# A change to a kernel

A Trainium2 kernel in Tile for eight cores. Each change is traced through the code before it is run; then its result is given, and at the end why.

## The inputs

From the reference program:

~~~python
kernel_name = 'mk_xattn_ffn_d1_seqx_r8_9951dc'
~~~

The reference program's inputs, by name, type and shape, before any split over the cores:

~~~text
x: bfloat16 [32, 64, 128]
ctx_1024: bfloat16 [32, 64, 128]
L0_xattn_w_q: bfloat16 [128, 128]
L0_xattn_w_k: bfloat16 [128, 128]
L0_xattn_w_v: bfloat16 [128, 128]
L0_ffn_shared_w1: bfloat16 [512, 128]
L0_ffn_shared_w2: bfloat16 [128, 512]
L0_ffn_experts_w1: bfloat16 [8, 512, 128]
L0_ffn_experts_w2: bfloat16 [8, 128, 512]
L0_ffn_gate_w: bfloat16 [8, 128]
~~~

## The kernel

This version passes the check below.

~~~python
import concourse.bass as bass
from concourse import mybir
from concourse.libnrt import CoreAddress, get_dma_mask_from_physical, logical_to_physical_core_id
BF = mybir.dt.bfloat16
F32 = mybir.dt.float32
U32 = mybir.dt.uint32
ALU = mybir.AluOpType
ACT = mybir.ActivationFunctionType
AX = mybir.AxisListType
ENG = mybir.EngineType
def input_shard_spec():
    eight = ("core_a", "core_b", "hbm")
    return {"x": (eight, None, None), "ctx_1024": (eight, None, None)}
def kernel(tc, ins, outs):
    nc = tc.nc
    P, D, T, E, H, HT = 128, 128, 2, 8, 512, 4
    out = outs[0]
    x_d = ins["x"][:, :, :].rearrange("b s d -> (b s) d").rearrange("(t p) d -> p t d", p=P)
    c_d = ins["ctx_1024"][:, :, :].rearrange("b s d -> (b s) d").rearrange("(t p) d -> p t d", p=P)
    with tc.sbuf_pool(name="sb", bufs=1) as sb, tc.sbuf_pool(name="work", bufs=3) as wk, \
            tc.manual_schedule(engines={ENG.PE, ENG.Activation, ENG.DVE, ENG.Pool, ENG.SP}):
        def t_(shape, dt, name):
            return sb.tile(shape, dt, name=name)
        fps_cm = tc.psum_pool(name="fps", bufs=1)
        fps = fps_cm.__enter__()
        def front(name, shape, dt=F32):
            return fps.tile(shape, dt, name=name, tag="f", bufs=7)
        X = t_([P, T, D], BF, "X")
        cT = t_([P, 1, T * P], BF, "cT")
        wq = t_([P, D], BF, "wq")
        wkk = t_([P, D], BF, "wkk")
        wv = t_([P, D], BF, "wv")
        gw = t_([E, D], BF, "gw")
        w1s = t_([P, 1, H], BF, "w1s")
        w2s = t_([P, HT, D], BF, "w2s")
        w1d = ins["L0_ffn_experts_w1"][:, :, :].rearrange("e h d -> (e h) d")
        w2d = ins["L0_ffn_experts_w2"][:, :, :].rearrange("e d h -> (e d) h")
        G = 4
        w1T = [t_([P, 1, G * H], BF, f"w1T{g}") for g in range(E // G)]
        w2T = [t_([P, HT, G * D], BF, f"w2T{g}") for g in range(E // G)]
        ident = t_([P, P], BF, "ident")
        cen = t_([P, P], BF, "cen")
        mask = t_([P, P], BF, "mask")
        iota = t_([P, E], F32, "iota")
        eps1 = t_([P, 1], F32, "eps1")
        junk = t_([P, 256], BF, "junk")
        NEG = -1e30
        nc.sync.dma_start(out=X[:], in_=x_d)
        nc.sync.dma_start(out=wq[:], in_=ins["L0_xattn_w_q"][:, :])
        nc.sync.dma_start_transpose(out=cT[:], in_=ins["ctx_1024"][:, :, :].rearrange("b s d -> (b s) d"))
        nc.gpsimd.dma_start(out=wkk[:], in_=ins["L0_xattn_w_k"][:, :])
        nc.scalar.preload_act_table_set("natural_log_exp_and_others")
        nc.sync.dma_start_transpose(out=w1s[:], in_=ins["L0_ffn_shared_w1"][:, :])
        nc.sync.dma_start_transpose(out=w1T[0][:], in_=w1d[0:G * H, :])
        nc.sync.dma_start_transpose(out=w2s[:], in_=ins["L0_ffn_shared_w2"][:, :])
        nc.sync.dma_start_transpose(out=w2T[0][:], in_=w2d[0:G * D, :])
        nc.sync.dma_start_transpose(out=w1T[1][:], in_=w1d[G * H:2 * G * H, :])
        nc.sync.dma_start_transpose(out=w2T[1][:], in_=w2d[G * D:2 * G * D, :])
        nc.vector.memset(junk[:], 0.0)
        nc.vector.memset(ident[:], 0.0)
        nc.vector.memset(eps1[:], 1e-5 * D)
        nc.vector.memset(mask[:], 0.0)
        nc.gpsimd.affine_select(out=ident[:], in_=ident[:], compare_op=ALU.not_equal, fill=1.0, base=0, pattern=[[-1, P]], channel_multiplier=1)
        nc.gpsimd.dma_start(out=wv[:], in_=ins["L0_xattn_w_v"][:, :])
        nc.gpsimd.affine_select(out=mask[:], in_=mask[:], compare_op=ALU.is_ge, fill=NEG, base=0, pattern=[[-1, P]], channel_multiplier=1)
        nc.gpsimd.memset(mask[64:128, 0:64], NEG)
        nc.gpsimd.dma_start(out=gw[:], in_=ins["L0_ffn_gate_w"][:, :])
        nc.gpsimd.iota(iota[:], pattern=[[1, E]], base=0, channel_multiplier=0, allow_small_or_imprecise_dtypes=True)
        nc.vector.tensor_scalar_add(cen[:], ident[:], -1.0 / D)
        xtp = front("xtp", [P, T, P], BF)
        dum = fps.tile([P, 512], F32, name="dum", tag="d", bufs=1)
        def spin(n, w=P):
            for _ in range(n):
                nc.tensor.matmul(dum[:, 0:w], lhsT=junk[:, 0:P], rhs=junk[:, 0:w], start=True, stop=True)
        def stats(st, mv, src):
            nc.vector.bn_stats(out=st, in_=src)
            nc.vector.bn_aggr(out=mv, in_=st)
        st1 = t_([P, T, 6], F32, "st1")
        mv1 = t_([P, T, 2], F32, "mv1")
        rs = t_([P, T], F32, "rs")
        lnv = t_([P, T], F32, "lnv")
        wqc = t_([P, P], BF, "wqc")
        xT = t_([P, T, P], BF, "xT")
        qT = t_([P, T, P], BF, "qT")
        kT = t_([P, T, P], BF, "kT")
        V = t_([P, T, P], BF, "V")
        spin(6, 256)
        wqcp = front("wqcp", [P, P])
        ktp = [front(f"ktp{t}", [P, P]) for t in range(T)]
        qtp = [front(f"qtp{t}", [P, P]) for t in range(T)]
        S0 = front("S0", [P, P])
        for t in range(T):
            nc.tensor.transpose(xtp[:, t, :], X[:, t, :], ident[:])
        nc.tensor.matmul(wqcp[:], lhsT=cen[:], rhs=wq[:], start=True, stop=True)
        nc.tensor.matmul(S0[:], lhsT=ident[:], rhs=mask[:], start=True, stop=False)
        for t in range(T):
            nc.vector.bn_stats(out=st1[:, t, :], in_=X[:, t, :])
        nc.vector.tensor_copy(xT[:, 0, :], xtp[:, 0, :])
        for t in range(T):
            nc.vector.bn_aggr(out=mv1[:, t, :], in_=st1[:, t, :])
        nc.scalar.copy(wqc[:], wqcp[:])
        nc.scalar.copy(xT[:, 1, :], xtp[:, 1, :])
        nc.scalar.activation(lnv[:], mv1[:, :, 1], ACT.Ln, bias=eps1[:], scale=float(D))
        S1 = front("S1", [P, P])
        S = [S0, S1]
        vp = front("vp", [P, T, P])
        nc.tensor.matmul(ktp[0][:], lhsT=wkk[:], rhs=cT[:, 0, 0:P], start=True, stop=True)
        nc.tensor.matmul(qtp[0][:], lhsT=wqc[:], rhs=xT[:, 0, :], start=True, stop=True)
        nc.tensor.matmul(ktp[1][:], lhsT=wkk[:], rhs=cT[:, 0, P:2 * P], start=True, stop=True)
        nc.tensor.matmul(qtp[1][:], lhsT=wqc[:], rhs=xT[:, 1, :], start=True, stop=True)
        for t in range(T):
            nc.vector.tensor_copy(kT[:, t, :], ktp[t][:])
            nc.scalar.copy(qT[:, t, :], qtp[t][:])
            if t == 0:
                nc.scalar.activation(rs[:], lnv[:], ACT.Exp, scale=-0.5)
        nrs = t_([P, T], F32, "nrs")
        nc.vector.tensor_scalar_mul(nrs[:], rs[:], -1.0)
        nc.tensor.matmul(S0[:], lhsT=qT[:, 0, :], rhs=kT[:, 0, :], start=False, stop=True)
        nc.tensor.matmul(S1[:], lhsT=ident[:], rhs=mask[:], start=True, stop=False)
        nc.tensor.matmul(S1[:], lhsT=qT[:, 1, :], rhs=kT[:, 1, :], start=False, stop=True)
        for t in range(T):
            nc.tensor.matmul(vp[:, t, :], lhsT=cT[:, 0, t * P:(t + 1) * P], rhs=wv[:], start=True, stop=True)
        spin(5)
        nmr = t_([P, T], F32, "nmr")
        pr = t_([P, T, P], BF, "pr")
        sm = t_([P, T], F32, "sm")
        low = t_([P, P], F32, "low")
        for t in range(T):
            nc.vector.tensor_scalar(low[:], S[t][:], nrs[:, t:t + 1], 3e38, ALU.mult, ALU.min, accum_out=nmr[:, t:t + 1])
        nc.scalar.activation(pr[:, 0, :], S[0][:], ACT.Exp, bias=nmr[:, 0:1], scale=rs[:, 0:1], accum_out=sm[:, 0:1])
        nc.scalar.copy(V[:], vp[:])
        nc.scalar.activation(pr[:, 1, :], S[1][:], ACT.Exp, bias=nmr[:, 1:2], scale=rs[:, 1:2], accum_out=sm[:, 1:2])
        ri = t_([P, T], F32, "ri")
        smb = t_([P, 1], BF, "smb")
        e2 = t_([P, 1], F32, "e2")
        dg = t_([P, P], BF, "dg")
        pT = t_([P, T, P], BF, "pT")
        x2 = t_([P, T, P], F32, "x2")
        st2 = t_([P, T, 6], F32, "st2")
        mv2 = t_([P, T, 2], F32, "mv2")
        r2 = t_([P, T], F32, "r2")
        xn = t_([P, T, P], BF, "xn")
        xnT = t_([P, T, P], BF, "xnT")
        ptp = [front(f"ptp{t}", [P, P], BF) for t in range(T)]
        op1 = front("op1", [P, P])
        gwp = front("gwp", [P, E], BF)
        z0 = front("z0", [P, P])
        gT = t_([P, E], BF, "gT")
        nc.tensor.transpose(ptp[0][:], pr[:, 0, :], ident[:])
        nc.vector.tensor_scalar_mul(dg[:], ident[:], sm[:, 0:1])
        nc.vector.tensor_copy(pT[:, 0, :], ptp[0][:])
        nc.tensor.transpose(gwp[:], gw[:], ident[0:E, 0:E])
        nc.scalar.copy(gT[:], gwp[:])
        spin(1)
        nc.tensor.matmul(z0[:], lhsT=dg[:], rhs=X[:, 0, :], start=True, stop=False)
        spin(1)
        nc.tensor.matmul(z0[:], lhsT=pT[:, 0, :], rhs=V[:, 0, :], start=False, stop=True)
        nc.tensor.transpose(ptp[1][:], pr[:, 1, :], ident[:])
        nc.scalar.copy(pT[:, 1, :], ptp[1][:])
        nc.vector.tensor_copy(smb[:], sm[:, 0:1])
        nc.vector.tensor_scalar(e2[:], smb[:], smb[:], 1e-5, ALU.mult, ALU.mult)
        nc.vector.reciprocal(ri[:, 0:1], smb[:])
        spin(5)
        nc.tensor.matmul(op1[:], lhsT=pT[:, 1, :], rhs=V[:, 1, :], start=True, stop=True)
        spin(7)
        fps_cm.__exit__(None, None, None)
        stats(st2[:, 0, :], mv2[:, 0, :], z0[:])
        nc.vector.reciprocal(ri[:, 1:2], sm[:, 1:2])
        nc.vector.tensor_scalar_mul(x2[:, 0, :], z0[:], ri[:, 0:1])
        nc.vector.scalar_tensor_tensor(x2[:, 1, :], op1[:], ri[:, 1:2], X[:, 1, :], ALU.mult, ALU.add)
        mhalf = t_([P, 1], F32, "mhalf")
        ve = t_([P, 1], F32, "ve")
        euler = t_([P, 1], F32, "euler")
        nc.gpsimd.memset(mhalf[:], -0.5)
        nc.gpsimd.memset(euler[:], 2.718281828459045)
        nc.scalar.activation(lnv[:, 0:1], mv2[:, 0, 1:2], ACT.Ln, bias=e2[:])
        nc.scalar.activation(r2[:, 0:1], lnv[:, 0:1], ACT.Exp, scale=-0.5)
        nc.scalar.preload_act_table_set("silu_and_others")
        nc.vector.tensor_scalar(xn[:, 0, :], z0[:], mv2[:, 0, 0:1], r2[:, 0:1], ALU.subtract, ALU.mult)
        nc.vector.bn_stats(out=st2[:, 1, :], in_=x2[:, 1, :])
        nc.vector.bn_aggr(out=mv2[:, 1, :], in_=st2[:, 1, :])
        nc.vector.tensor_scalar_add(ve[:], mv2[:, 1, 1:2], 1e-5)
        nc.gpsimd.tensor_tensor(r2[:, 1:2], ve[:], mhalf[:], op=ALU.pow)
        every = [[t_([P // 2, 4, 2, D], BF, f"every{t}{g}") for g in range(2)] for t in range(T)]
        with tc.psum_pool(name="ps", bufs=1) as ps:
            def big(name, shape, dt=F32):
                return ps.tile(shape, dt, name=name, tag="h", bufs=3)
            def small(name, shape, dt=F32):
                return ps.tile(shape, dt, name=name, tag="a", bufs=2)
            xnp0 = small("xnp0", [P, P], BF)
            nc.tensor.transpose(xnp0[:], xn[:, 0, :], ident[:])
            h_of = {i: big(f"h{i}", [P, 2, HT, P]) for i in range(2)}
            for k in range(HT):
                nc.tensor.matmul(h_of[1][:, 1, k, :], lhsT=junk[:, 0:P], rhs=junk[:, 0:P], start=True, stop=True)
            nc.vector.tensor_copy(xnT[:, 0, :], xnp0[:])
            nc.vector.tensor_scalar(xn[:, 1, :], x2[:, 1, :], mv2[:, 1, 0:1], r2[:, 1:2], ALU.subtract, ALU.mult)
            lgp = [None, None]
            def logits(t):
                lgp[t] = small(f"lgp{t}", [P, E])
                nc.tensor.matmul(lgp[t][:], lhsT=xnT[:, t, :], rhs=gT[:], start=True, stop=True)
            m8 = t_([P, T, 8], F32, "m8")
            i8 = t_([P, T, 8], U32, "i8")
            idf = t_([P, T, 2], F32, "idf")
            df = t_([P, T], F32, "df")
            ex = t_([P, T], F32, "ex")
            ex1 = t_([P, T], F32, "ex1")
            ga = t_([P, T, 2, E], F32, "ga")
            gs = t_([P, T, E], F32, "gs")
            gates = t_([P, T, E], F32, "gates")
            lg = t_([P, T, E], F32, "lg")
            def route_lg(t):
                nc.vector.tensor_copy(lg[:, t, :], lgp[t][:])
            def route_a(t):
                nc.vector.tensor_tensor(df[:, t:t + 1], m8[:, t, 1:2], m8[:, t, 0:1], op=ALU.subtract)
                nc.vector.max_index(i8[:, t, :], m8[:, t, :], lg[:, t, :])
            def route_exp(t):
                nc.gpsimd.tensor_tensor(ex[:, t:t + 1], euler[:], df[:, t:t + 1], op=ALU.pow)
            def route_hot(t):
                eng = nc.vector if t == 0 else nc.gpsimd
                eng.tensor_copy(idf[:, t, :], i8[:, t, 0:2])
                for k in range(2):
                    eng.tensor_scalar(ga[:, t, k, :], iota[:], idf[:, t, k:k + 1], None, ALU.is_equal)
            def route_b(t):
                nc.vector.tensor_scalar_add(ex1[:, t:t + 1], ex[:, t:t + 1], 1.0)
                nc.vector.scalar_tensor_tensor(gs[:, t, :], ga[:, t, 1, :], ex[:, t:t + 1], ga[:, t, 0, :], ALU.mult, ALU.add)
                nc.vector.reciprocal(ex1[:, t:t + 1], ex1[:, t:t + 1])
                nc.vector.tensor_scalar_mul(gates[:, t, :], gs[:, t, :], ex1[:, t:t + 1])
            groups = [[(0, -1)], [(0, 0), (0, 1)], [(0, 2), (0, 3)], [(1, -1), (1, 0)], [(1, 1), (1, 2)],
                      [(1, 3)], [(0, 4), (0, 5)], [(0, 6), (0, 7)], [(1, 4), (1, 5)], [(1, 6)], [(1, 7)]]
            acc = t_([P, T, D], F32, "acc")
            y = [t_([P, D], BF, f"y{t}") for t in range(T)]
            s_of, o_of = {}, {}
            n = len(groups)
            def up(i, only=None):
                if i not in h_of:
                    h_of[i] = big(f"h{i}", [P, 2, HT, P])
                h = h_of[i]
                for j, (t, e) in enumerate(groups[i]):
                    if only is not None and j != only:
                        continue
                    for k in range(HT):
                        if e < 0:
                            w = w1s[:, 0, k * P:(k + 1) * P]
                        else:
                            o = (e % G) * H + k * P
                            w = w1T[e // G][:, 0, o:o + P]
                        nc.tensor.matmul(h[:, j, k, :], lhsT=w, rhs=xnT[:, t, :], start=True, stop=True)
            def silu(i):
                m = len(groups[i])
                s = wk.tile([P, 2, HT, P], BF, name=f"s{i}", tag="s")
                nc.scalar.activation(s[:, 0:m], h_of[i][:, 0:m], ACT.Silu)
                s_of[i] = s
            def down(i):
                m = len(groups[i])
                if i == n - 3:
                    o = [small(f"o{i}a", [P, D])[:], big(f"o{i}b", [P, D])[:]]
                elif i == n - 1:
                    o = [big(f"o{i}", [P, D])[:]]
                else:
                    ot = small(f"o{i}", [P, 2, D])
                    o = [ot[:, j, :] for j in range(m)]
                for j, (t, e) in enumerate(groups[i]):
                    for k in range(HT):
                        if e < 0:
                            w = w2s[:, k, :]
                        else:
                            w = w2T[e // G][:, k, (e % G) * D:(e % G + 1) * D]
                        nc.tensor.matmul(o[j], lhsT=s_of[i][:, j, k, :], rhs=w, start=(k == 0), stop=(k == HT - 1))
                o_of[i] = o
            def fold(i, only=None):
                for j, (t, e) in enumerate(groups[i]):
                    if only is not None and j != only:
                        continue
                    o = o_of[i][j]
                    a = acc[:, t, :]
                    if e < 0:
                        nc.vector.tensor_add(a, o, x2[:, t, :])
                    else:
                        nc.vector.scalar_tensor_tensor(y[t][:] if e == E - 1 else a, o, gates[:, t, e:e + 1], a, ALU.mult, ALU.add)
            xnp1 = small("xnp1", [P, P], BF)
            seen = t_([P, 1], F32, "seen")
            up(0)
            silu(0)
            up(1)
            silu(1)
            logits(0)
            route_lg(0)
            up(2, 0)
            nc.tensor.transpose(xnp1[:], xn[:, 1, :], ident[:])
            up(2, 1)
            nc.vector.max(m8[:, 0, :], lg[:, 0, :])
            nc.vector.tensor_copy(xnT[:, 1, :], xnp1[:])
            route_a(0)
            route_exp(0)
            silu(2)
            down(0)
            logits(1)
            route_lg(1)
            route_hot(0)
            fold(0)
            route_b(0)
            for i in range(n):
                if i > 0:
                    down(i)
                if i + 3 < n:
                    up(i + 3)
                    silu(i + 3)
                if i == 3:
                    route_b(1)
                if i == n - 1:
                    nc.vector.tensor_copy(seen[:], o_of[i][0][:, 0:1])
                if i == 1:
                    nc.vector.max(m8[:, 1, :], lg[:, 1, :])
                    fold(i, 0)
                    route_a(1)
                    route_exp(1)
                    route_hot(1)
                    fold(i, 1)
                elif i > 1:
                    fold(i)
            out_v = out[:, :, :].rearrange("b s d -> (b s) d").rearrange("(g r t a b) d -> t g a r (b d)", g=2, r=4, t=T, b=2)
            with tc.collective(replica_groups=[list(range(8))], shared_outs=[e[:] for es in every for e in es], sems=2 * T) as cc:
                for arm in tc.SwitchCoreId([ENG.Pool, ENG.SP], n=128):
                    me = arm.logical % 8
                    here = int(arm) % 128
                    def core(r):
                        return logical_to_physical_core_id(arm.logical - me + r, arm.node_id_4)
                    to = CoreAddress.from_physical(core(0))
                    engines = get_dma_mask_from_physical(here, core(0))
                    g = me // 4
                    for t in range(T):
                        sem = cc.sems[2 * t + g].sem
                        pieces = [([y[t][p:p + 1, :]], [bass.Dst(every[t][g][p // 2:p // 2 + 1, me % 4, p % 2, :], rid=to.rid, pnc=to.pnc, write_sem=sem)]) for p in range(P)]
                        cc.remote_dma_fused([bass.RemoteDMATransfer(dma_engine_mask=engines, pieces=pieces)])
                    if me == 0:
                        for t in range(T):
                            for g in range(2):
                                n_in = sum(get_dma_mask_from_physical(core(4 * g + r), here).bit_count() for r in range(4))
                                cc.wait_inc(cc.sems[2 * t + g], n_in, acquire=[every[t][g][:]])
                                eng = nc.gpsimd if g == 1 else nc.sync
                                eng.dma_start(out=out_v[t, g], in_=every[t][g][:].rearrange("a r b d -> a r (b d)"))
~~~

## The check

Each version is built for the chip and then run in the instruction-level simulator with its race detector on. The run must end, and the outputs must be finite and agree with the reference within bounds. A version can fail by a data race, a semaphore race, a deadlock, NaN or inf, wrong values, a read of memory that it has not written, or a refusal by the build. The simulator fills memory that was never written with NaN and refuses most reads of bytes that still belong to an earlier tile. Tile gives a tile its slot at its first write; tiles of one tag take their slots in the order in which the code first writes them, while other ready work may be reordered; a deadlock over slots is found when the kernel is built.

## Change 1, to the kernel above

~~~diff
--- before.py
+++ after.py
@@ -215,18 +215,19 @@
                 nc.vector.max_index(i8[:, t, :], m8[:, t, :], lg[:, t, :])
             def route_exp(t):
                 nc.gpsimd.tensor_tensor(ex[:, t:t + 1], euler[:], df[:, t:t + 1], op=ALU.pow)
+                nc.gpsimd.tensor_scalar_add(ex1[:, t:t + 1], ex[:, t:t + 1], 1.0)
             def route_hot(t):
                 eng = nc.vector if t == 0 else nc.gpsimd
                 eng.tensor_copy(idf[:, t, :], i8[:, t, 0:2])
                 for k in range(2):
                     eng.tensor_scalar(ga[:, t, k, :], iota[:], idf[:, t, k:k + 1], None, ALU.is_equal)
             def route_b(t):
-                nc.vector.tensor_scalar_add(ex1[:, t:t + 1], ex[:, t:t + 1], 1.0)
+                nc.vector.reciprocal(ex1[:, t:t + 1], ex1[:, t:t + 1])
                 nc.vector.scalar_tensor_tensor(gs[:, t, :], ga[:, t, 1, :], ex[:, t:t + 1], ga[:, t, 0, :], ALU.mult, ALU.add)
-                nc.vector.reciprocal(ex1[:, t:t + 1], ex1[:, t:t + 1])
+            def route_c(t):
                 nc.vector.tensor_scalar_mul(gates[:, t, :], gs[:, t, :], ex1[:, t:t + 1])
-            groups = [[(0, -1)], [(0, 0), (0, 1)], [(0, 2), (0, 3)], [(1, -1), (1, 0)], [(1, 1), (1, 2)],
-                      [(1, 3)], [(0, 4), (0, 5)], [(0, 6), (0, 7)], [(1, 4), (1, 5)], [(1, 6)], [(1, 7)]]
+            groups = [[(0, -1)], [(0, 0), (0, 1)], [(0, 2), (1, -1)], [(0, 3), (1, 0)], [(1, 1), (1, 2)], [(1, 3)],
+                      [(0, 4), (1, 4)], [(0, 5), (0, 6)], [(0, 7), (1, 5)], [(1, 6)], [(1, 7)]]
             acc = t_([P, T, D], F32, "acc")
             y = [t_([P, D], BF, f"y{t}") for t in range(T)]
             s_of, o_of = {}, {}
@@ -254,7 +255,7 @@
                 m = len(groups[i])
                 if i == n - 3:
                     o = [small(f"o{i}a", [P, D])[:], big(f"o{i}b", [P, D])[:]]
-                elif i == n - 1:
+                elif i > n - 3:
                     o = [big(f"o{i}", [P, D])[:]]
                 else:
                     ot = small(f"o{i}", [P, 2, D])
@@ -287,36 +288,37 @@
             route_lg(0)
             up(2, 0)
             nc.tensor.transpose(xnp1[:], xn[:, 1, :], ident[:])
-            up(2, 1)
+            down(0)
             nc.vector.max(m8[:, 0, :], lg[:, 0, :])
             nc.vector.tensor_copy(xnT[:, 1, :], xnp1[:])
             route_a(0)
             route_exp(0)
+            up(2, 1)
             silu(2)
-            down(0)
             logits(1)
             route_lg(1)
             route_hot(0)
+            nc.vector.max(m8[:, 1, :], lg[:, 1, :])
+            route_b(0)
+            route_a(1)
             fold(0)
-            route_b(0)
+            route_c(0)
+            route_exp(1)
+            route_hot(1)
             for i in range(n):
                 if i > 0:
                     down(i)
                 if i + 3 < n:
                     up(i + 3)
                     silu(i + 3)
-                if i == 3:
-                    route_b(1)
                 if i == n - 1:
                     nc.vector.tensor_copy(seen[:], o_of[i][0][:, 0:1])
-                if i == 1:
-                    nc.vector.max(m8[:, 1, :], lg[:, 1, :])
+                if i == 2:
                     fold(i, 0)
-                    route_a(1)
-                    route_exp(1)
-                    route_hot(1)
+                    route_b(1)
                     fold(i, 1)
-                elif i > 1:
+                    route_c(1)
+                elif i > 0:
                     fold(i)
             out_v = out[:, :, :].rearrange("b s d -> (b s) d").rearrange("(g r t a b) d -> t g a r (b d)", g=2, r=4, t=T, b=2)
             with tc.collective(replica_groups=[list(range(8))], shared_outs=[e[:] for es in every for e in es], sems=2 * T) as cc:
~~~

### Trace

1. The diff in order.
 - `route_exp` gains `nc.gpsimd.tensor_scalar_add(ex1[:, t:t + 1], ex[:, t:t + 1], 1.0)`, touching `ex` and `ex1` in SBUF on Pool.
 - `route_b` loses the DVE add and keeps the reciprocal and the `gs` op. The `gates` multiply moves to the new `route_c`.
 - `groups` is regrouped; it has 11 entries as before.
 - `down`: `elif i > n - 3` sends o9 as well as o10 to tag "h".
 - Prologue: `down(0)` moves before `up(2, 1)`. `max`, `route_a`, `route_exp` and `route_hot` of t=1 move before the loop. `route_c(0)` is added.
 - Loop: `route_b(1)` goes between the two folds of i=2, with `route_c(1)` after them; i=1 takes a plain `fold`.

2. Pool add. A tensor-with-scalar form on Pool already stands in `route_hot(1)`. Its neighbour is the `pow` that writes `ex` on Pool just before. That page warns that consecutive Pool instructions do not order different Q7 cores. Here each partition reads its own partition's value, which the same core wrote, and Tile tracks the dependency as well. The add is legal and its source is written.

3. Does `ex1` have one writer per stage? For t=0 Pool writes `ex1[:, 0:1]` in `route_exp(0)`, the DVE reciprocal rewrites it in place in `route_b(0)`, and `route_c(0)` reads it. For t=1 the same happens on column 1. In code order `route_exp(0)` precedes `route_b(0)`, and `route_exp(1)` in the prologue precedes `route_b(1)` at i=2. The cross-engine edges run over tracked tiles, so Tile places the waits. The value is still 1/(1+ex), computed in fp32. No column is inverted twice, because each `route_b` runs once.

4. Groups by hand. t=0: -1 (group 0), 0 and 1 (1), 2 (2), 3 (3), 4 (6), 5 and 6 (7), 7 (8). t=1: -1 (2), 0 (3), 1 and 2 (4), 3 (5), 4 (6), 5 (8), 6 (9), 7 (10). Every expert appears once for each t.
 The shared entry initialises `acc`: (0,-1) in `fold(0)` comes before (0,0), and (1,-1) in `fold(2, 1)` comes before (1,0) in `fold(3)`.
 Expert 7 writes `y[t]` from `acc`: (0,7) in group 8 follows (0,6) in group 7, and (1,7) in group 10 follows (1,6). The sums are whole.

5. Are gates ready when used? The first t=0 gate is read in `fold(1)`; `route_c(0)` is traced before the loop. The first t=1 gate is read by (1,0) in `fold(3)`; `route_c(1)` is traced at i=2. `fold(2, 1)` is the shared entry and takes `x2`, not a gate. `gs` for t=1 reads `ga[:, 1]`, written by `route_hot(1)` on Pool before the loop. Closed by `route_c(1)` standing at i=2.

6. `up(2, 1)` now means (1,-1), reading `xnT[:, 1, :]`. Is it written first? The lines run `nc.vector.tensor_copy(xnT[:, 1, :], xnp1[:])`, `route_a(0)`, `route_exp(0)`, `up(2, 1)`, so the write precedes the read in the trace and Tile makes PE wait. `up(2, 0)` is (0,2), reading `xnT[:, 0]`, which was written earlier. `silu(2)` follows both, with m = 2, so both halves of h2 are written.

7. Tag "a", two slots of one bank. First writes in code order: xnp0, lgp0, xnp1, o0, lgp1, o1, o2, up to o7, then o8a.
 - xnp1 needs xnp0 freed by the `xnT[:, 0]` copy, which is earlier.
 - o0 needs lgp0 freed by `route_lg(0)`, which stands before `up(2, 0)`.
 - lgp1 needs xnp1 freed by the `xnT[:, 1]` copy, which stands before `logits(1)`.
 - o1 needs lgp1 freed by `route_lg(1)` in the prologue.
 - o2 needs o0 freed by `fold(0)` in the prologue.
 - o3 needs o1: `fold(1)` ends at i=1. The middle trip o5 needs o3, folded at i=3. o8a needs o6, folded at i=6.
 Every release is traced before the write that needs it.

8. Is there a PE/DVE cycle, now that `down(0)` stands before `up(2, 1)`? PE order: `up(2,0)`, transpose xnp1, `down(0)`, `up(2,1)`, `logits(1)`. `down(0)` waits for s0, already queued on ACT, and for lgp0. DVE order: `route_lg(0)`, max 0, `xnT[:, 1]` copy, `route_a(0)`, `route_lg(1)`. The copy needs only the transpose, and `route_lg(1)` needs `logits(1)`, which needs that copy. DVE then meets `route_b(0)`, which waits for Pool's `route_exp(0)`; that waits for `df`, already issued by DVE. `fold(0)` needs o0, earlier on PE. Each wait points backwards, so no cycle exists.

9. Tag "h", three slots of 2·4·128·4 = 4096 bytes, two banks each: six banks, plus two for "a", eight in all. Sizes are unchanged.
 First writes: h1 (junk), h0, h2, h3 and so on to h10 at i=7, then o8b, o9, o10. h3 at i=0 needs a slot freed by `silu(0)` or `silu(1)`. h10 needs h7, released by `silu(7)`, queued at i=4. o8b needs h8 freed by `silu(8)` at i=5. o9 needs h9 freed by `silu(9)` at i=6. o10 needs h10 freed by `silu(10)` at i=7, or o8b freed by `fold(8)`. All come before.

10. Does the o9 branch lose an entry? `o = [big(f"o{i}", [P, D])[:]]` has one element and `groups[9]` is `[(1, 6)]`, `groups[10]` is `[(1, 7)]`. The i = 8 branch gives two elements and `groups[8]` has two. `groups[5]` has one and takes the `ot` branch with m = 1. Indices fit. `seen` reads `o_of[10][0][:, 0:1]`, which is written.

11. Tag "s", bufs 3: s3 at i=0 needs s0, read last by `down(0)` in the prologue. s4 at i=1 follows `down(1)`; s10 at i=7 follows `down(7)`. Single-member groups write and read `s[:, 0:1]` only. No unwritten half is read.

12. PSUM accumulation. In `ot` [P,2,D] two groups share a bank. j=0 finishes all four k before j=1 starts with `start=True`. The Trainium skill's PSUM page says a start clears bits over the bank but not data, so j=0's finished sum survives. The folds follow both groups in the trace, and Tile serialises the two engines within a bank. `fold(2, 0)` and `fold(2, 1)` both come after the whole of `down(2)`.

13. t=1 routing moved ahead: max on `lg[:, 1]` follows `route_lg(1)`; `route_a(1)` follows that max; `route_exp(1)` reads `df[:, 1:2]` and `route_hot(1)` reads `i8[:, 1]`, both written by `route_a(1)`. Distinct columns keep t=0 values intact. The collective tail still finds both `y` tiles finished before it.

14. Weighing: no fault remains. The riskiest new access is `up(2, 1)` reading `xnT[:, 1, :]` with `down(0)` ahead of it on PE; the copy from `xnp1`, placed above `up(2, 1)` and dependent on nothing later, closes it. The forecast is that the change keeps the result and the run ends.

Verdict before the run: it passes the check (chance of passing: 92 in 100).

### Result

The version passed the check.

## Why change 1 passed

A near version read memory that it had not written, or went out of bounds:

~~~text
concourse.bass_interp.WorkerFailure: Worker process crashed during simulation: 1 (exit code 1), 2 (exit code 1), 3 (exit code 1), 4 (exit code 1), 5 (exit code 1), 6 (exit code 1), 7 (exit code 1), 8 (exit code 1)
Worker 1 raised RuntimeError: Attempt to read data for sbuf tensor xnT_226 (id: 48) accessed memory that's uninitialized
(The other workers' errors are in this exception's `raised`, and on stderr.)
~~~

From that version to this one:

~~~diff
--- before.py
+++ after.py
@@ -289,11 +289,11 @@
             up(2, 0)
             nc.tensor.transpose(xnp1[:], xn[:, 1, :], ident[:])
-            up(2, 1)
+            down(0)
             nc.vector.max(m8[:, 0, :], lg[:, 0, :])
             nc.vector.tensor_copy(xnT[:, 1, :], xnp1[:])
             route_a(0)
             route_exp(0)
+            up(2, 1)
             silu(2)
-            down(0)
             logits(1)
             route_lg(1)
~~~

The regrouping turns `groups[2]` from `[(0, 2), (0, 3)]` into `[(0, 2), (1, -1)]`. So `up(2, 1)` now takes `rhs=xnT[:, t, :]` with t=1, where the passing kernel read `xnT[:, 0, :]`, written long before.

The only writer of the other half is `nc.vector.tensor_copy(xnT[:, 1, :], xnp1[:])`. Tile takes dependencies in the order the code traces accesses, so a read traced above that copy gets no wait on it. The rule comes from the code and Tile's tracking; the message confirms it.

The near version keeps `up(2, 1)` directly after the transpose into `xnp1`, above the copy. All eight workers crashed; the one printed message, worker 1's, says a read of sbuf tensor `xnT_226` touched uninitialized memory. The message does not name the reading instruction, but the code leaves only one: the matmuls of `up(2, 1)` are the only readers of `xnT` traced above the write of the half they read.

This version puts `up(2, 1)` after the copy, `route_a(0)` and `route_exp(0)`. PE then waits for the copy. `down(0)` fills the place on PE, needing only `s0`, `w2s` and a slot of tag "a", which `route_lg(0)` frees. `logits(1)`, the other early reader of that half, follows the copy in both versions.

Neither version was run on a chip.

The trace in hindsight. The forecast was right. Step 6 decided it: it read `groups[2]` as sending (1,-1) to `up(2, 1)`, found the copy that writes `xnT[:, 1, :]`, and placed the copy first. Step 14 named the same read as the riskiest, and the near version's message bears that out.

Recounted: 11 groups with every expert once per t, 4096 bytes for each "h" slot, six banks plus two making eight, and the slot turnovers of steps 7, 9 and 11.

The run settles the doubts over a slot deadlock (steps 7 to 9) and over values and gate order (steps 4, 5 and 13). For the adjacent Pool `pow` and add of step 2 it settles nothing about the chip. No step leaned on a left-out line.

To carry over. When a table of work items is regrouped, look up which buffer half each fixed call such as `up(2, 1)` now reads, and check that its writer is traced above that call.
